# A change to a kernel

A Trainium2 kernel in Tile. Each change is traced through the code before it is run; then its result is given, and at the end why.

## The inputs

The reference program's inputs, by name, type and shape:

~~~text
x: float32 [1, 384, 384, 128]
L0_conv_norm_g: float32 [128]
L0_conv_norm_b: float32 [128]
L0_conv_Wa: float32 [128, 128]
L0_conv_ba: float32 [128]
L0_conv_Wb: float32 [128, 128]
L0_conv_bb: float32 [128]
L0_conv_Wga: float32 [128, 128]
L0_conv_bga: float32 [128]
L0_conv_Wgb: float32 [128, 128]
L0_conv_bgb: float32 [128]
L0_conv_Wo: float32 [128, 128]
L0_conv_bo: float32 [128]
L0_conv_Wgo: float32 [128, 128]
L0_conv_bgo: float32 [128]
L0_conv_normo_g: float32 [128]
L0_conv_normo_b: float32 [128]
L1_conv_W_left: float32 [128, 128]
L1_conv_b_left: float32 [128]
L1_conv_W_right: float32 [128, 128]
L1_conv_b_right: float32 [128]
L1_conv_W_gate: float32 [128, 128]
L1_conv_b_gate: float32 [128]
L1_conv_W_eq: float32 [128, 128]
L1_conv_b_eq: float32 [128]
L1_conv_W_out: float32 [128, 128]
L1_conv_b_out: float32 [128]
L1_conv_ln_scale: float32 [128]
L1_conv_ln_bias: float32 [128]
~~~

## The kernel

This version passes the check below.

~~~python
from contextlib import ExitStack
import concourse.bass as bass
import concourse.tile as tile
from concourse import mybir
from concourse.masks import make_identity
from concourse._compat import with_exitstack
FP = mybir.dt.float32
AF = mybir.ActivationFunctionType
ALU = mybir.AluOpType
AX = mybir.AxisListType
PSUM = bass.MemoryType.PSUM
DRAM = bass.MemoryType.DRAM
EPS = 1e-5
@with_exitstack
def kernel_body(ctx: ExitStack, tc: tile.TileContext, ins, out: bass.AP):
    nc = tc.nc
    ctx.enter_context(tc.manual_schedule())
    P = 128
    x = ins["x"][0]
    N, C = x.shape[1], x.shape[2]
    NB = N // P
    y_out = out[0]
    const = ctx.enter_context(tc.tile_pool(name="const", bufs=1))
    dram = ctx.enter_context(tc.tile_pool(name="dram", bufs=1, space=DRAM))
    A = dram.tile([P, N, N], FP, tag="A", name="A")
    B = dram.tile([P, N, N], FP, tag="B", name="B")
    G = dram.tile([N, N, C], FP, tag="G", name="G")
    Z = dram.tile([N, N, C], FP, tag="Z", name="Z")
    X = [dram.tile([P, P, N], FP, tag=f"X{q}", name=f"X{q}") for q in range(NB)]
    def ctile(shape, name):
        return const.tile(shape, FP, tag=name, name=name)
    ident = ctile([P, P], "ident")
    make_identity(nc, ident)
    center = ctile([P, P], "center")
    mhalf = ctile([P, 16], "mhalf")
    nc.gpsimd.memset(mhalf, -0.5)
    def column(name, q=None):
        t = ctile([P, 1], "c_" + name)
        (q or nc.sync).dma_start(out=t, in_=ins[name].rearrange("(c o) -> c o", o=1))
        return t
    def rows(name, q=None):
        t = ctile([P, C], "r_" + name)
        (q or nc.sync).dma_start(out=t, in_=ins[name].partition_broadcast(P))
        return t
    def matrix(name):
        t = ctile([P, P], "m_" + name)
        nc.sync.dma_start(out=t, in_=ins[name])
        return t
    L0, L1 = "L0_conv_", "L1_conv_"
    wT, bcol = {}, {}
    w_o0 = ctile([P, P], "w_o0")
    nb_w, ob_w = ctile([P, P], "nb_w"), ctile([P, P], "ob_w")
    def over(t, n):
        return t[:, None, :].to_broadcast([P, n, C])
    CG, CX, CT, BR = 64, 16, 4, 32
    TS = CX // CT
    NT = NB * (N // CX)
    with tc.tile_pool(name="wprep", bufs=6) as wp, tc.tile_pool(name="p1x", bufs=4) as px, tc.tile_pool(name="p1s", bufs=3) as ps, tc.tile_pool(
        name="p1o", bufs=2
    ) as po, tc.tile_pool(name="p1t", bufs=2, space=PSUM) as ppt, tc.tile_pool(
        name="p1p", bufs=6, space=PSUM
    ) as ppp:
        tiles, turned, bts, gated, b_out_of = {}, {}, {}, {}, []
        def place(n):
            rb, c = divmod(n, N // CX)
            return rb * P, c * CX
        def fetch(n, parts=1):
            if n >= NT:
                return
            r0, c0 = place(n)
            xt = px.tile([P, CX, C], FP, tag="xt", name=f"xt_{n}")
            for k in range(0, CX, CX // parts):
                nc.sync.dma_start(
                    out=xt[:, k : k + CX // parts, :], in_=x[r0 : r0 + P, c0 + k : c0 + k + CX // parts, :]
                )
            tiles[n] = {
                "x": xt,
                "st": ps.tile([P, CX, 6], FP, tag="st", name=f"st_{n}"),
                "mv": ps.tile([P, CX, 2], FP, tag="mv", name=f"mv_{n}"),
                "rstd": ps.tile([P, CX], FP, tag="rstd", name=f"rstd_{n}"),
                "off": ps.tile([P, CX], FP, tag="off", name=f"off_{n}"),
            }
        def statistics(n, t):
            if n >= NT:
                return
            for c in range(t * CT, (t + 1) * CT):
                nc.vector.bn_stats(tiles[n]["st"][:, c, :], tiles[n]["x"][:, c, :])
                nc.vector.bn_aggr(tiles[n]["mv"][:, c, :], tiles[n]["st"][:, c, :])
        def norm_factors(n, c0=0, c1=CX):
            if n >= NT:
                return
            mv, rstd, off = (tiles[n][k][:, c0:c1] for k in ("mv", "rstd", "off"))
            nc.gpsimd.tensor_scalar(rstd, mv[:, :, 1], EPS, None, ALU.add)
            nc.gpsimd.tensor_tensor(rstd, rstd, mhalf[:, 0 : c1 - c0], ALU.pow)
            nc.gpsimd.tensor_tensor(off, mv[:, :, 0], rstd, ALU.mult)
            nc.gpsimd.tensor_scalar(off, off, -1.0, None, ALU.mult)
            if c0 == 0:
                tiles[n]["zn"] = px.tile([P, CX, C], FP, tag="zn", name=f"zn_{n}", bufs=2)
        def normalise(n, t, cs=range(CT)):
            if n >= NT:
                return
            g = tiles[n]
            for c in (t * CT + k for k in cs):
                nc.scalar.activation(
                    g["zn"][:, c, :], g["x"][:, c, :], AF.Identity,
                    bias=g["off"][:, c : c + 1], scale=g["rstd"][:, c : c + 1],
                )
        def residual(n):
            if n >= NT:
                return
            r0, c0 = place(n)
            zb = po.tile([P, CX, C], FP, tag="zb", name=f"zb_{n}")
            nc.gpsimd.tensor_tensor(zb, tiles[n]["x"], over(b_out, CX), ALU.add)
            nc.gpsimd.dma_start(out=Z[r0 : r0 + P, c0 : c0 + CX, :], in_=zb)
        def turn(s):
            n, t = divmod(s, TS)
            if n >= NT:
                return
            ptr = ppt.tile([P, CT, P], FP, tag="ptr", name=f"ptr_{s}")
            for c in range(CT):
                nc.tensor.transpose(ptr[:, c, :], tiles[n]["zn"][:, t * CT + c, :], ident)
            turned[s] = ptr
        def turned_out(s):
            if s // TS >= NT:
                return
            zT = ps.tile([P, CT, P], FP, tag="zT", name=f"zT_{s}")
            nc.scalar.copy(zT, turned[s])
            turned[s] = zT
        def gate(s):
            n, t = divmod(s, TS)
            gs = gated.pop(s)
            gt = tiles[n]["gt"]
            nc.scalar.activation(gt[:, t * CT : (t + 1) * CT, :], gs, AF.Sigmoid)
            if t == TS - 1:
                r0, c0 = place(n)
                nc.gpsimd.dma_start(out=G[r0 : r0 + P, c0 : c0 + CX, :], in_=gt)
                tiles.pop(n - 1, None)
        def step(s):
            n, t = divmod(s, TS)
            r0, c0 = place(n)
            if t == 0:
                fetch(n + 3)
                if n:
                    norm_factors(n + 1)
                tiles[n]["at"] = po.tile([P, CX, P], FP, tag="at", name=f"at_{n}")
                tiles[n]["gt"] = po.tile([P, CX, C], FP, tag="gt", name=f"gt_{n}")
                if c0 % CG == 0:
                    bts[n // (CG // CX)] = po.tile([P, P, CG], FP, tag="bt", name=f"bt_{n}")
            at, bt = tiles[n]["at"], bts[n // (CG // CX)]
            k0 = c0 % CG + t * CT
            zT = turned.pop(s)
            ahead = (n + 1, t - 1) if t else (n, TS - 1)
            def proj(k):
                pk = ppp.tile([P, CT, P], FP, tag="pk", name=f"p{k}_{s}")
                nc.tensor.matmul(pk, lhsT=wT[k], rhs=zT, start=True, stop=True)
                return pk
            def sigmoid(k, pg):
                sg = ps.tile([P, CT, P], FP, tag="sg", name=f"sg{k}_{s}")
                nc.scalar.activation(sg, pg, AF.Sigmoid, bias=bcol["g" + k])
                return sg
            if n == 0:
                statistics(1, t)
                norm_factors(1, t * CT, t * CT + CT)
            statistics(n + 2, t)
            pga, pa = proj("ga"), proj("a")
            sga = sigmoid("a", pga)
            if s:
                gate(s - 1)
            normalise(*ahead, range(CT // 2))
            nc.vector.scalar_tensor_tensor(
                at[:, t * CT : (t + 1) * CT, :], pa, bcol["a"], sga, ALU.add, ALU.mult
            )
            if t == TS - 1:
                nc.gpsimd.dma_start(out=A[:, c0 : c0 + CX, r0 : r0 + P], in_=at)
            pgb = proj("gb")
            sgb = sigmoid("b", pgb)
            turn(s + 1)
            turned_out(s + 1)
            normalise(*ahead, range(CT // 2, CT))
            pb = proj("b")
            nc.vector.scalar_tensor_tensor(
                bt[:, :, k0 : k0 + CT].rearrange("d r c -> d c r"), pb, bcol["b"], sgb, ALU.add, ALU.mult
            )
            pgo = ppp.tile([P, CT, C], FP, tag="pk", name=f"pgo_{s}")
            for c in range(CT):
                nc.tensor.matmul(pgo[:, c, :], lhsT=zT[:, c, :], rhs=wT["go"], start=True, stop=True)
            gs = ps.tile([P, CT, C], FP, tag="gs", name=f"gs_{s}")
            nc.vector.tensor_tensor(gs, pgo, over(gate_bias, CT), ALU.add)
            gated[s] = gs
            if n == 1 and t < 3:
                residual(t)
            if n > 1 and t == 1:
                residual(n + 1)
            if k0 + CT == CG:
                b_out_of.extend((bt, r0, c0 + CX - CG, k) for k in range(0, P, BR))
            if t == TS - 1:
                store_b(len(b_out_of) if n == NT - 1 else 1)
        def store_b(pieces):
            for bt, r0, k0, r in b_out_of[:pieces]:
                nc.sync.dma_start(out=B[:, r0 + r : r0 + r + BR, k0 : k0 + CG], in_=bt[:, r : r + BR, :])
            del b_out_of[:pieces]
        def weight(k, q):
            w = wp.tile([P, P], FP, tag="w", name="w_" + k)
            q.dma_start(out=w, in_=ins[L0 + "W" + k])
            wT[k] = w
        def prepare(k):
            both = ppp.tile([P, CT, P], FP, tag="pk", name="w_" + k)
            pt, pb = both[:, 0, :], both[:, 1, :]
            nc.tensor.transpose(pt, wT[k], ident)
            raw = wp.tile([P, P], FP, tag="raw", name="raw_" + k, bufs=2)
            nc.vector.tensor_copy(raw, pt)
            scaled = ctile([P, P], "wT_" + k)
            nc.vector.tensor_scalar(scaled, raw, og if k == "o" else ng, None, ALU.mult)
            if k in ("go", "o"):
                bias = o_bias if k == "o" else gate_bias
                nc.tensor.matmul(pb, lhsT=ob_w if k == "o" else nb_w, rhs=raw, start=True, stop=True)
                nc.vector.tensor_tensor(bias, pb, bias, ALU.add)
            else:
                nc.tensor.matmul(pb[:, 0:1], lhsT=raw, rhs=nb, start=True, stop=True)
                nc.vector.tensor_tensor(bcol[k], pb[:, 0:1], bcol[k], ALU.add)
            wT[k] = scaled
        fetch(0, TS)
        for k in ("ga", "a", "gb", "b", "go"):
            weight(k, nc.scalar)
        ng, nb = column(L0 + "norm_g"), column(L0 + "norm_b")
        for k in ("ga", "a", "gb", "b"):
            bcol[k] = column(L0 + "b" + k)
        fetch(1)
        gate_bias = rows(L0 + "bgo")
        fetch(2)
        b_out, b_off = rows(L1 + "b_out"), column(L1 + "b_out")
        og, ob, o_bias = column(L0 + "normo_g"), column(L0 + "normo_b"), rows(L0 + "bo")
        weight("o", nc.sync)
        w_left, w_eq, w_right, w_gate, w_out = (
            matrix(L1 + k) for k in ("W_left", "W_eq", "W_right", "W_gate", "W_out")
        )
        b_left, b_eq, b_right, b_gate = (column(L1 + k) for k in ("b_left", "b_eq", "b_right", "b_gate"))
        ln_s, ln_b = rows(L1 + "ln_scale"), rows(L1 + "ln_bias")
        prepare("ga")
        prepare("a")
        for t in range(TS):
            statistics(0, t)
            norm_factors(0, t * CT, t * CT + CT)
            if t < TS - 1:
                normalise(0, t)
            if t == 0:
                turn(0)
                turned_out(0)
                prepare("gb")
                prepare("b")
                nc.vector.tensor_copy(nb_w, nb.to_broadcast([P, P]))
            if t == 1:
                prepare("go")
        for s in range(NT * TS):
            step(s)
            if s == TS:
                nc.vector.tensor_copy(ob_w, ob.to_broadcast([P, P]))
                prepare("o")
                nc.vector.tensor_scalar(center, ident, -1.0 / C, None, ALU.add)
                pc = ppp.tile([P, CT, P], FP, tag="pk", name="pc")[:, 0, :]
                nc.tensor.matmul(pc, lhsT=center, rhs=wT["o"], start=True, stop=True)
                nc.vector.tensor_copy(w_o0, pc)
                nc.vector.tensor_copy(w_o0[0:1, :], o_bias[0:1, :])
                nc.vector.tensor_tensor(w_left, w_left, w_eq, ALU.add)
                nc.vector.tensor_tensor(b_left, b_left, b_eq, ALU.add)
                nc.vector.tensor_scalar(b_right, b_right, float(N), None, ALU.mult)
                nc.vector.tensor_scalar(b_off, b_off, -1.0, None, ALU.mult)
        gate(NT * TS - 1)
    def by_third(t):
        return t.rearrange("i (q p) -> i q p", q=NB)
    sums = ctx.enter_context(tc.tile_pool(name="sums", bufs=1, reuse_waits="tile"))
    x0, s1, s2, rs0 = (sums.tile([P, NB, N], FP, tag=k, name=k) for k in ("x0", "s1", "s2", "rs0"))
    nc.gpsimd.memset(s1, 0.0)
    nc.gpsimd.memset(s2, 0.0)
    LAST, AHEAD, R = 8, 6, 4
    pl = ctx.enter_context(tc.tile_pool(name="p3l", bufs=3, reuse_waits="tile"))
    group = {}
    def load(u):
        if u % R:
            return
        xr = pl.tile([P, R, N], FP, tag="xr", name=f"xr_{u}")
        zr = pl.tile([P, R, NB, C], FP, tag="zr", name=f"zr_{u}")
        gr = pl.tile([P, R, NB, C], FP, tag="gr", name=f"gr_{u}")
        u1 = u % P
        nc.sync.dma_start(out=xr, in_=X[u // P][:, u1 : u1 + R, :])
        nc.sync.dma_start(out=gr, in_=G[u : u + R].rearrange("i (p q) c -> p i q c", q=NB))
        nc.sync.dma_start(out=zr, in_=Z[u : u + R].rearrange("i (p q) c -> p i q c", q=NB))
        g = {"x": xr, "z": zr, "g": gr}
        g["total"] = pl.tile([P, R], FP, tag="total", name=f"total_{u}", bufs=4)
        g["right"] = pl.tile([P, R], FP, tag="right", name=f"right_{u}", bufs=4)
        group[u // R] = g
    def deviation(ib, bank):
        def work(k):
            return sums.tile([P, N], FP, tag="w" + k, name=f"{k}_{ib}")
        v, t, r, sg, sd = (work(k) for k in ("v", "t", "r", "sg", "sd"))
        nc.scalar.activation(t, s1[:, ib, :], AF.Square, scale=1.0 / C)
        yield
        nc.vector.scalar_tensor_tensor(v, s2[:, ib, :], 1.0 / C, t, ALU.mult, ALU.subtract)
        nc.vector.tensor_scalar(v, v, 0.0, EPS, ALU.max, ALU.add)
        nc.scalar.activation(sg, v, AF.Sqrt)
        yield
        nc.vector.reciprocal(r, sg)
        yield
        nc.scalar.activation(t, r, AF.Square)
        nc.vector.scalar_tensor_tensor(t, t, -0.5, v, ALU.mult, ALU.mult)
        yield
        nc.vector.scalar_tensor_tensor(r, t, 1.5, r, ALU.add, ALU.mult)
        yield
        nc.vector.tensor_tensor(sd, v, r, ALU.mult)
        nc.sync.dma_start(out=X[ib][0], in_=sd)
        yield
        yield
        pr = bank(ib)
        for q in range(NB):
            nc.tensor.transpose(pr[:, q * P : (q + 1) * P], r[:, q * P : (q + 1) * P], ident)
        nc.scalar.copy(rs0[:, :, ib * P : (ib + 1) * P], pr.rearrange("p (q i) -> p q i", q=NB))
    def advance(g, n=1):
        for _ in range(n):
            next(g, None)
    with tc.tile_pool(name="p2", bufs=LAST, reuse_waits="tile") as p2, tc.tile_pool(
        name="p2s", bufs=12, reuse_waits="tile"
    ) as p2s, tc.tile_pool(name="p2p", bufs=5, space=PSUM, reuse_waits="tile") as pp2, tc.tile_pool(
        name="p2q", bufs=2, space=PSUM, reuse_waits="tile"
    ) as pq2, tc.tile_pool(name="p2t", bufs=1, space=PSUM, reuse_waits="tile") as pt2:
        factors, squares = {}, []
        def fetch(d):
            if d >= C:
                return
            ad = p2.tile([P, NB, N], FP, tag="ad", name=f"ad_{d}")
            bd = p2.tile([P, NB, N], FP, tag="bd", name=f"bd_{d}")
            nc.sync.dma_start(out=ad, in_=A[d].rearrange("(q p) i -> p q i", p=P))
            nc.sync.dma_start(out=bd, in_=B[d].rearrange("(q p) k -> p q k", p=P))
            factors[d] = ad, bd
        def add_squares():
            while squares:
                sq, ib = squares.pop()
                nc.vector.tensor_tensor(s2[:, ib, :], sq, s2[:, ib, :], ALU.add)
        def product(d, ib):
            ad, bd = factors[d]
            pm = pp2.tile([P, N], FP, tag="pm", name=f"pm_{d}_{ib}")
            for q in range(NB):
                nc.tensor.matmul(
                    pm, lhsT=ad[:, q, ib * P : (ib + 1) * P], rhs=bd[:, q, :],
                    start=(q == 0), stop=(q == NB - 1),
                )
            if d == 0:
                nc.scalar.copy(by_third(x0[:, ib, :]), pm.rearrange("i (p q) -> i q p", q=NB))
                return
            xd = p2s.tile([P, N], FP, tag="xd", name=f"xd_{d}_{ib}")
            nc.vector.tensor_tensor(
                by_third(xd), pm.rearrange("i (p q) -> i q p", q=NB), by_third(x0[:, ib, :]), ALU.subtract
            )
            add_squares()
            sq = pq2.tile([P, N], FP, tag="sq", name=f"sq_{d}_{ib}")
            nc.scalar.activation(sq, xd, AF.Square)
            squares.append((sq, ib))
            nc.gpsimd.tensor_tensor(s1[:, ib, :], s1[:, ib, :], xd, ALU.add)
            nc.sync.dma_start(out=X[ib][d], in_=xd)
        for d in range(AHEAD):
            fetch(d)
        for d in range(C - LAST):
            fetch(d + AHEAD)
            for ib in range(NB):
                product(d, ib)
        for d in range(C - LAST + AHEAD, C):
            fetch(d)
        behind = None
        for ib in range(NB):
            if ib == NB - 1:
                load(0)
                load(R)
            for d in range(C - LAST, C):
                product(d, ib)
                if behind:
                    advance(behind)
            add_squares()
            behind = deviation(
                ib, lambda b: pt2.tile([P, N], FP, tag="pr", name=f"pr_{b}")
                if b < NB - 1 else pp.tile([P, N], FP, tag="ptr", name="pr_last")
            )
        advance(behind, 2)
    with tc.tile_pool(name="p3s", bufs=4, reuse_waits="tile") as ps, tc.tile_pool(
        name="p3g", bufs=4, reuse_waits="tile"
    ) as pg3, tc.tile_pool(name="p3y", bufs=2, space=PSUM, reuse_waits="tile") as pyp, tc.tile_pool(
        name="p3p", bufs=1, space=PSUM, reuse_waits="tile"
    ) as pp:
        pairs, hs, wos = {}, {}, {}
        def of(u):
            return group[u // R], u % R
        def turn(u):
            g, i = of(u)
            ptr = pp.tile([P, N], FP, tag="ptr", name=f"ptr3_{u}")
            for q in range(NB):
                nc.tensor.transpose(ptr[:, q * P : (q + 1) * P], pairs[u][:, q, :], ident)
            pairT = ps.tile([P, N], FP, tag="pairT", name=f"pairT_{u}")
            nc.scalar.activation(pairT, ptr, AF.Identity, bias=b_off, accum_out=g["total"][:, i : i + 1])
            hs[u] = pairT
        def out_weights(u):
            g, i = of(u)
            w_o = ps.tile([P, P], FP, tag="w_o", name=f"w_o_{u}")
            nc.scalar.activation(w_o, w_out, AF.Copy, scale=g["right"][:, i : i + 1])
            wos[u] = w_o
        def gate_product(u):
            pleft, sg = hs[u]
            h = ps.tile([P, N], FP, tag="h", name=f"h_{u}", bufs=8)
            nc.vector.scalar_tensor_tensor(h, pleft, b_left, sg, ALU.add, ALU.mult)
            hs[u] = h
        def layer_1(u):
            g, i = of(u)
            if i == 0:
                g["res"] = pg3.tile([P, R, NB, C], FP, tag="res", name=f"res_{u}")
                g["st"] = pg3.tile([P, R, NB, 6], FP, tag="st3", name=f"st3_{u}")
                g["mv"] = pg3.tile([P, R, NB, 2], FP, tag="mv3", name=f"mv3_{u}")
            pf = pyp.tile([P, NB, C], FP, tag="pf", name=f"pf_{u}")
            h, w_o = hs.pop(u), wos.pop(u)
            for q in range(NB):
                nc.tensor.matmul(pf[:, q, :], lhsT=h[:, q * P : (q + 1) * P], rhs=w_o, start=True, stop=True)
            nc.vector.tensor_tensor(g["res"][:, i], pf, pairs.pop(u), ALU.add)
        def layer_0(u, v):
            now, past = 0 <= u < N, 0 <= v < N
            if now:
                g, i = of(u)
                py = pyp.tile([P, NB, C], FP, tag="py", name=f"py_{u}")
                for q in range(NB):
                    nc.tensor.matmul(
                        py[:, q, :], lhsT=g["x"][:, i, q * P : (q + 1) * P], rhs=w_o0, start=True, stop=True
                    )
                pairs[u] = ps.tile([P, NB, C], FP, tag="pair", name=f"pair_{u}", bufs=12)
            for q in range(NB):
                if now:
                    nc.vector.scalar_tensor_tensor(
                        py[:, q, :], py[:, q, :], rs0[:, q, u : u + 1], g["g"][:, i, q, :], ALU.mult, ALU.mult
                    )
                if past:
                    b, k = of(v)
                    nc.vector.bn_stats(b["st"][:, k, q, :], b["res"][:, k, q, :])
            if now:
                nc.vector.tensor_tensor(pairs[u], py, g["z"][:, i], ALU.add)
            if past:
                for q in range(NB):
                    nc.vector.bn_aggr(b["mv"][:, k, q, :], b["st"][:, k, q, :])
        def norm_factors(u):
            if u % R:
                return
            g, _ = of(u)
            rs = pg3.tile([P, R, NB], FP, tag="rs1", name=f"rs1_{u}")
            nc.gpsimd.tensor_scalar(rs, g["mv"][:, :, :, 1], EPS, None, ALU.add)
            nc.gpsimd.tensor_tensor(rs, rs, mhalf[:, 0 : R * NB].rearrange("p (r q) -> p r q", r=R), ALU.pow)
            off = pg3.tile([P, R, NB], FP, tag="off", name=f"off_{u}")
            nc.gpsimd.tensor_tensor(off, g["mv"][:, :, :, 0], rs, ALU.mult)
            nc.gpsimd.tensor_scalar(off, off, -1.0, None, ALU.mult)
            g["rs"], g["off"] = rs, off
        def normalise(u):
            g, i = of(u)
            for q in range(NB):
                nc.scalar.activation(
                    g["res"][:, i, q, :], g["res"][:, i, q, :], AF.Identity,
                    bias=g["off"][:, i, q : q + 1], scale=g["rs"][:, i, q : q + 1],
                )
        def project(u):
            pairT = hs[u]
            pleft = pyp.tile([P, N], FP, tag="pleft", name=f"pleft_{u}")
            nc.tensor.matmul(pleft, lhsT=w_left, rhs=pairT, start=True, stop=True)
            pg = pp.tile([P, 512], FP, tag="pg", name=f"pg_{u}")
            nc.tensor.matmul(pg[:, 0:N], lhsT=w_gate, rhs=pairT, start=True, stop=True)
            g = group.get(u // R - 1) if u % R == 0 else None
            if g:
                right(g, pg)
            sg = ps.tile([P, N], FP, tag="sg3", name=f"sg3_{u}")
            nc.scalar.activation(sg, pg[:, 0:N], AF.Sigmoid, bias=b_gate)
            if g:
                nc.scalar.activation(g["right"], pg[:, N : N + R], AF.Identity, bias=b_right)
            hs[u] = pleft, sg
        def right(g, pg):
            nc.tensor.matmul(pg[:, N : N + R], lhsT=w_right, rhs=g["total"], start=True, stop=True)
        def last_right(u):
            if u == N:
                g, pg = group[N // R - 1], pp.tile([P, 512], FP, tag="pg", name="pg_last")
                right(g, pg)
                nc.scalar.activation(g["right"], pg[:, N : N + R], AF.Identity, bias=b_right)
        def store(u):
            if u >= N - 2 * R:
                g, i = of(u)
                res = g["res"][:, i]
                nc.vector.tensor_tensor(res, res, over(ln_s, NB), ALU.mult)
                nc.vector.tensor_tensor(res, res, over(ln_b, NB), ALU.add)
                nc.sync.dma_start(out=y_out[u].rearrange("(p q) c -> p q c", q=NB), in_=res)
            elif u % R == 0:
                g = group.pop(u // R)
                res = g["res"].rearrange("p r q c -> p (r q) c")
                nc.gpsimd.tensor_tensor(res, res, over(ln_s, R * NB), ALU.mult)
                nc.gpsimd.tensor_tensor(res, res, over(ln_b, R * NB), ALU.add)
                nc.sync.dma_start(out=y_out[u : u + R].rearrange("i (p q) c -> p i q c", q=NB), in_=g["res"])
        stages = (
            (load, -2 * R), (gate_product, 3), (turn, 2), (out_weights, 7), (layer_1, 8), (layer_0, 0),
            (norm_factors, 12), (normalise, 13), (project, 2), (last_right, 2), (store, 17),
        )
        for u in range(N + stages[-1][1]):
            for stage, lag in stages:
                if stage is layer_0:
                    stage(u, u - 8)
                elif 0 <= u - lag < N or (stage is last_right and u - lag == N):
                    stage(u - lag)
            advance(behind)
_INS = ["x"] + [
    "L0_conv_" + k
    for k in (
        "norm_g norm_b Wa ba Wb bb Wga bga Wgb bgb Wo bo Wgo bgo normo_g normo_b".split()
    )
] + [
    "L1_conv_" + k
    for k in (
        "W_left b_left W_right b_right W_gate b_gate W_eq b_eq W_out b_out ln_scale ln_bias".split()
    )
]
_OUT = (1, 384, 384, 128)
def kernel(**inputs):
    import numpy as _np
    import concourse.bacc as _bacc
    import concourse.tile as _tile
    from concourse import mybir as _mybir
    from concourse.bass_utils import run_bass_kernel_spmd as _run
    nc = _bacc.Bacc("TRN2", target_bir_lowering=False, num_devices=1)
    arrays, args = {}, {}
    for name in _INS:
        a = _np.ascontiguousarray(inputs[name])
        arrays[f"in_{name}_dram"] = a
        args[name] = nc.dram_tensor(
            f"in_{name}_dram", a.shape, _mybir.dt.from_np(a.dtype), kind="ExternalInput"
        ).ap()
    out = nc.dram_tensor("out_0_dram", _OUT, FP, kind="ExternalOutput").ap()
    with _tile.TileContext(nc) as tc:
        kernel_body(tc, args, out)
    r = _run(nc, [arrays], core_ids=[0])
    return r.results[0]["out_0_dram"]
~~~

## The check

Each version is built for the chip and then run in the instruction-level simulator with its race detector on. The run must end, and the outputs must be finite and agree with the reference within bounds. A version can fail by a data race, a semaphore race, a deadlock, NaN or inf, wrong values, a read of memory that it has not written, or a refusal by the build. The simulator fills memory that was never written with NaN and refuses most reads of bytes that still belong to an earlier tile. Tile gives a tile its slot at its first write; tiles of one tag take their slots in the order in which the code first writes them, while other ready work may be reordered; a deadlock over slots is found when the kernel is built.

## Change 1, to the kernel above

~~~diff
--- before.py
+++ after.py
@@ -64,26 +64,29 @@
         def place(n):
             rb, c = divmod(n, N // CX)
             return rb * P, c * CX
-        def fetch(n, parts=1):
+        def fetch(n):
+            for _ in fetch_parts(n, 1):
+                pass
+        def fetch_parts(n, parts):
             if n >= NT:
                 return
             r0, c0 = place(n)
             xt = px.tile([P, CX, C], FP, tag="xt", name=f"xt_{n}")
+            tiles[n] = {
+                "x": xt,
+                "st": ps.tile([P, CX, 6], FP, tag="st", name=f"st_{n}", bufs=4),
+                "mv": ps.tile([P, CX, 2], FP, tag="mv", name=f"mv_{n}", bufs=4),
+                "rstd": ps.tile([P, CX], FP, tag="rstd", name=f"rstd_{n}", bufs=4),
+                "off": ps.tile([P, CX], FP, tag="off", name=f"off_{n}", bufs=4),
+            }
             for k in range(0, CX, CX // parts):
                 nc.sync.dma_start(
                     out=xt[:, k : k + CX // parts, :], in_=x[r0 : r0 + P, c0 + k : c0 + k + CX // parts, :]
                 )
-            tiles[n] = {
-                "x": xt,
-                "st": ps.tile([P, CX, 6], FP, tag="st", name=f"st_{n}"),
-                "mv": ps.tile([P, CX, 2], FP, tag="mv", name=f"mv_{n}"),
-                "rstd": ps.tile([P, CX], FP, tag="rstd", name=f"rstd_{n}"),
-                "off": ps.tile([P, CX], FP, tag="off", name=f"off_{n}"),
-            }
-        def statistics(n, t):
-            if n >= NT:
-                return
-            for c in range(t * CT, (t + 1) * CT):
+                yield
+        def statistics(first, last):
+            for k in range(first, min(last, NT * CX)):
+                n, c = divmod(k, CX)
                 nc.vector.bn_stats(tiles[n]["st"][:, c, :], tiles[n]["x"][:, c, :])
                 nc.vector.bn_aggr(tiles[n]["mv"][:, c, :], tiles[n]["st"][:, c, :])
         def norm_factors(n, c0=0, c1=CX):
@@ -135,12 +138,20 @@
                 r0, c0 = place(n)
                 nc.gpsimd.dma_start(out=G[r0 : r0 + P, c0 : c0 + CX, :], in_=gt)
                 tiles.pop(n - 1, None)
+        CATCH_UP = 3 * TS
+        FIRST_FACTORS = {
+            0: ((1, 0, 4),), 1: ((1, 4, 8),), 2: ((1, 8, 12),), 3: ((1, 12, 16),),
+            4: ((2, 0, 4),), 5: ((2, 4, 12),), 6: ((2, 12, 16),), 7: ((3, 0, 8),), 9: ((3, 8, 16),),
+        }
+        FIRST_RESIDUALS = {3: 0, 7: 1, 8: 2, 10: 3}
+        def columns_ahead(s):
+            return CX + CT * s + 2 * min(max(s - TS, 0), 2 * TS)
         def step(s):
             n, t = divmod(s, TS)
             r0, c0 = place(n)
             if t == 0:
                 fetch(n + 3)
-                if n:
+                if s >= CATCH_UP:
                     norm_factors(n + 1)
                 tiles[n]["at"] = po.tile([P, CX, P], FP, tag="at", name=f"at_{n}")
                 tiles[n]["gt"] = po.tile([P, CX, C], FP, tag="gt", name=f"gt_{n}")
@@ -158,15 +169,15 @@
                 sg = ps.tile([P, CT, P], FP, tag="sg", name=f"sg{k}_{s}")
                 nc.scalar.activation(sg, pg, AF.Sigmoid, bias=bcol["g" + k])
                 return sg
-            if n == 0:
-                statistics(1, t)
-                norm_factors(1, t * CT, t * CT + CT)
-            statistics(n + 2, t)
+            statistics(columns_ahead(s), columns_ahead(s + 1))
+            for m, c0, c1 in FIRST_FACTORS.get(s, ()):
+                norm_factors(m, c0, c1)
             pga, pa = proj("ga"), proj("a")
             sga = sigmoid("a", pga)
             if s:
                 gate(s - 1)
-            normalise(*ahead, range(CT // 2))
+            if s >= CATCH_UP:
+                normalise(*ahead, range(CT // 2))
             nc.vector.scalar_tensor_tensor(
                 at[:, t * CT : (t + 1) * CT, :], pa, bcol["a"], sga, ALU.add, ALU.mult
             )
@@ -176,7 +187,9 @@
             sgb = sigmoid("b", pgb)
             turn(s + 1)
             turned_out(s + 1)
-            normalise(*ahead, range(CT // 2, CT))
+            if s == 0:
+                normalise(0, 2)
+            normalise(*ahead, range(CT // 2 if s >= CATCH_UP else 0, CT))
             pb = proj("b")
             nc.vector.scalar_tensor_tensor(
                 bt[:, :, k0 : k0 + CT].rearrange("d r c -> d c r"), pb, bcol["b"], sgb, ALU.add, ALU.mult
@@ -187,9 +200,10 @@
             gs = ps.tile([P, CT, C], FP, tag="gs", name=f"gs_{s}")
             nc.vector.tensor_tensor(gs, pgo, over(gate_bias, CT), ALU.add)
             gated[s] = gs
-            if n == 1 and t < 3:
-                residual(t)
-            if n > 1 and t == 1:
+            if s < CATCH_UP:
+                if s in FIRST_RESIDUALS:
+                    residual(FIRST_RESIDUALS[s])
+            elif t == 1:
                 residual(n + 1)
             if k0 + CT == CG:
                 b_out_of.extend((bt, r0, c0 + CX - CG, k) for k in range(0, P, BR))
@@ -210,23 +224,49 @@
             raw = wp.tile([P, P], FP, tag="raw", name="raw_" + k, bufs=2)
             nc.vector.tensor_copy(raw, pt)
             scaled = ctile([P, P], "wT_" + k)
-            nc.vector.tensor_scalar(scaled, raw, og if k == "o" else ng, None, ALU.mult)
-            if k in ("go", "o"):
-                bias = o_bias if k == "o" else gate_bias
-                nc.tensor.matmul(pb, lhsT=ob_w if k == "o" else nb_w, rhs=raw, start=True, stop=True)
-                nc.vector.tensor_tensor(bias, pb, bias, ALU.add)
+            nc.vector.tensor_scalar(scaled, raw, ng, None, ALU.mult)
+            if k == "go":
+                nc.tensor.matmul(pb, lhsT=nb_w, rhs=raw, start=True, stop=True)
+                nc.vector.tensor_tensor(gate_bias, pb, gate_bias, ALU.add)
             else:
                 nc.tensor.matmul(pb[:, 0:1], lhsT=raw, rhs=nb, start=True, stop=True)
                 nc.vector.tensor_tensor(bcol[k], pb[:, 0:1], bcol[k], ALU.add)
             wT[k] = scaled
-        fetch(0, TS)
+        def last_weights():
+            nc.vector.tensor_copy(ob_w, ob.to_broadcast([P, P]))
+            nc.vector.tensor_scalar(center, ident, -1.0 / C, None, ALU.add)
+            pt = ppp.tile([P, CT, P], FP, tag="pk", name="pt_o")[:, 0, :]
+            nc.tensor.transpose(pt, wT["o"], ident)
+            raw, scaled = (wp.tile([P, P], FP, tag="raw", name=k + "_o", bufs=2) for k in ("raw", "scaled"))
+            nc.vector.tensor_copy(raw, pt)
+            nc.vector.tensor_scalar(scaled, pt, og, None, ALU.mult)
+            yield
+            nc.vector.tensor_tensor(w_left, w_left, w_eq, ALU.add)
+            nc.vector.tensor_tensor(b_left, b_left, b_eq, ALU.add)
+            yield
+            both = ppp.tile([P, CT, P], FP, tag="pk", name="both_o")
+            nc.tensor.matmul(both[:, 0, :], lhsT=center, rhs=scaled, start=True, stop=True)
+            nc.tensor.matmul(both[:, 1, :], lhsT=ob_w, rhs=raw, start=True, stop=True)
+            nc.vector.tensor_scalar(b_right, b_right, float(N), None, ALU.mult)
+            nc.vector.tensor_scalar(b_off, b_off, -1.0, None, ALU.mult)
+            nc.vector.tensor_copy(w_o0, both[:, 0, :])
+            nc.vector.tensor_tensor(o_bias, both[:, 1, :], o_bias, ALU.add)
+            nc.vector.tensor_copy(w_o0[0:1, :], o_bias[0:1, :])
+        warm = wp.tile([P, 16], FP, tag="warm", name="warm", bufs=1)
+        x_parts = fetch_parts(0, TS)
+        next(x_parts)
         for k in ("ga", "a", "gb", "b", "go"):
             weight(k, nc.scalar)
+        nc.scalar.activation(warm, mhalf, AF.Sigmoid)
         ng, nb = column(L0 + "norm_g"), column(L0 + "norm_b")
         for k in ("ga", "a", "gb", "b"):
             bcol[k] = column(L0 + "b" + k)
+            if k in ("a", "b"):
+                next(x_parts)
+        for _ in x_parts:
+            pass
+        gate_bias = rows(L0 + "bgo")
         fetch(1)
-        gate_bias = rows(L0 + "bgo")
         fetch(2)
         b_out, b_off = rows(L1 + "b_out"), column(L1 + "b_out")
         og, ob, o_bias = column(L0 + "normo_g"), column(L0 + "normo_b"), rows(L0 + "bo")
@@ -236,35 +276,28 @@
         )
         b_left, b_eq, b_right, b_gate = (column(L1 + k) for k in ("b_left", "b_eq", "b_right", "b_gate"))
         ln_s, ln_b = rows(L1 + "ln_scale"), rows(L1 + "ln_bias")
+        def first_quarter(t):
+            statistics(t * CT, t * CT + CT)
+            norm_factors(0, t * CT, t * CT + CT)
+        first_quarter(0)
+        normalise(0, 0)
         prepare("ga")
         prepare("a")
-        for t in range(TS):
-            statistics(0, t)
-            norm_factors(0, t * CT, t * CT + CT)
-            if t < TS - 1:
-                normalise(0, t)
-            if t == 0:
-                turn(0)
-                turned_out(0)
-                prepare("gb")
-                prepare("b")
-                nc.vector.tensor_copy(nb_w, nb.to_broadcast([P, P]))
-            if t == 1:
-                prepare("go")
+        turn(0)
+        turned_out(0)
+        first_quarter(1)
+        normalise(0, 1)
+        prepare("gb")
+        prepare("b")
+        first_quarter(2)
+        nc.vector.tensor_copy(nb_w, nb.to_broadcast([P, P]))
+        prepare("go")
+        first_quarter(3)
+        later = last_weights()
         for s in range(NT * TS):
             step(s)
-            if s == TS:
-                nc.vector.tensor_copy(ob_w, ob.to_broadcast([P, P]))
-                prepare("o")
-                nc.vector.tensor_scalar(center, ident, -1.0 / C, None, ALU.add)
-                pc = ppp.tile([P, CT, P], FP, tag="pk", name="pc")[:, 0, :]
-                nc.tensor.matmul(pc, lhsT=center, rhs=wT["o"], start=True, stop=True)
-                nc.vector.tensor_copy(w_o0, pc)
-                nc.vector.tensor_copy(w_o0[0:1, :], o_bias[0:1, :])
-                nc.vector.tensor_tensor(w_left, w_left, w_eq, ALU.add)
-                nc.vector.tensor_tensor(b_left, b_left, b_eq, ALU.add)
-                nc.vector.tensor_scalar(b_right, b_right, float(N), None, ALU.mult)
-                nc.vector.tensor_scalar(b_off, b_off, -1.0, None, ALU.mult)
+            if s >= CATCH_UP:
+                next(later, None)
         gate(NT * TS - 1)
     def by_third(t):
         return t.rearrange("i (q p) -> i q p", q=NB)
~~~

### Trace

1. Hunks in order.
- `fetch` becomes a wrapper over the generator `fetch_parts`. Tags `st`, `mv`, `rstd`, `off` get `bufs=4`, and `statistics` takes a global column range.
- `CATCH_UP`, `FIRST_FACTORS`, `FIRST_RESIDUALS` and `columns_ahead` are new. The first 12 steps use them for statistics, factors and residuals.
- In `step`, a loop `for m, c0, c1 in FIRST_FACTORS.get(s, ())` is added. The `normalise` calls move behind `turned_out` for s < 12.
- `prepare` loses its "o" case. `last_weights` takes it over in three pieces (tags `pk`, `raw`).
- The prologue gains a `warm` tile and spread x parts. `gate_bias` loads earlier and the quarters are reordered.

2. Constants: P=128, N=384, NB=3, CX=16, CT=4, TS=4, NT=3*24=72, 288 steps, `CATCH_UP`=12.

3. Do the x parts all get issued? `fetch_parts(0, TS)` yields after each of four DMAs. One `next` comes at the start, two in the `bcol` loop at "a" and "b", and the rest in `for _ in x_parts`. All four are issued, covering columns 0..15. For n >= NT the generator returns before its first yield, so `fetch` does nothing.

4. Is every statistic taken before its factor? `columns_ahead`: s=0:16, 1:20, 2:24, 3:28, 4:32, 5:38, 6:44, 7:50, 8:56, 9:62, 10:68, 11:74, 12:80, 13:84.
- s=0..3 finish tile 1 a quarter at a time, with factors (1,0,4) to (1,12,16).
- s=4 has columns 32..37 and factor 32..35. s=5 reaches 43 and needs 36..43. s=6 reaches 49 and needs 44..47.
- s=7 reaches 55 and needs 48..55. s=9 reaches 67 and needs 56..63.
- At s=12, `norm_factors(4)` needs 64..79, and s=11 ended at 79. From there the window is 16(n+2)+4t, four columns a step. The last trips are cut by `min(last, NT * CX)`.

Every factor has its input.

5. Are the x tiles present? Tile 3 is fetched at s=0 and first measured at s=6. Tile 4 is fetched at s=4 and measured from s=9. Tile 5 is fetched at s=8 and measured from s=12. `xt` has 4 slots: xt_4 needs xt_0, whose last reader `residual(0)` is at s=3. xt_5 (s=8) needs `residual(1)` at s=7 and `normalise(1,3)` at s=4. xt_6 (s=12) needs `residual(2)` and `normalise(2,3)`, both at s=8. There is no slot cycle.

6. Does `turn` read written `zn`? The prologue normalises (0,0) and (0,1). Step 0 does `turn(1)`, then normalises (0,2) and (0,3). Later steps normalise quarter s+3, while `turn(s+1)` reads a quarter at least two steps old. zn_3 is named at s=7 but first written at s=9. zn_1 has its last turn at s=6, so two slots suffice.

7. Is any residual lost or popped? 0, 1, 2, 3 come at s=3, 7, 8, 10, and then `residual(n + 1)` starts with 4 at s=13. `tiles.pop(0)` is at s=8 and `tiles.pop(1)` at s=12, after their residuals.

8. Does the new loop in `step` disturb anything by its names? The step begins with `r0, c0 = place(n)`. `k0 = c0 % CG + t * CT` is computed before the loop and is safe. The loop targets `m, c0, c1` are locals of the same function, so `c0` is overwritten whenever s is a key. Readers of `c0` after the loop are `out=A[:, c0 : c0 + CX, r0 : r0 + P]` at t == 3, and `b_out_of.extend((bt, r0, c0 + CX - CG, k) ...)` when k0 + CT == CG.

9. Running that by hand for r0=0:
- s=3: place(0) gives c0=0. `3: ((1, 12, 16),)` leaves c0=12. The store goes to A[:, 12:28, 0:128] in place of 0:16.
- s=7: place(1) gives c0=16. `7: ((3, 0, 8),)` leaves c0=0. The store goes to A[:, 0:16, 0:128] in place of 16:32.
- s=11: no key, c0=32, so A[:, 32:48, 0:128] is right.
- The B extension first fires at s=15, which is no key, so B is right. `gate` and `residual` have their own `c0`.

10. What covers A rows 0..31 for i in 0..127? The stores cover 0..15 (tile 1's data, over part of tile 0's) and 16..27 (tile 0's columns 4..15). Rows 28..31 receive nothing. Tiles with other rb write other i ranges, and later tiles of rb=0 start at 32. So A[:, 28:32, 0:128] is never written on any schedule, while rows 0..27 hold misplaced values.

11. Who reads it? Phase 2's `fetch(d)` loads `A[d].rearrange("(q p) i -> p q i", p=P)`, the whole plane. For q=0, partitions 28..31 and i 0..127 it reads those unwritten bytes, already at d=0. `product(0, 0)` then uses `ad[:, 0, 0:128]` as lhsT, and the contraction over partitions takes in partitions 28..31. NaN there would reach all of `pm` for ib=0, then `x0`, `s1`, `s2` and the output.

12. `last_weights` runs at s=12, 13, 14. `raw` and `scaled` take the two `raw` slots, free since raw_b and raw_go ended. `both` holds two single matmuls with start=True in one bank. The Trainium skill's "PSUM — Partial Sum Buffer" says such a start clears bits, not data, so region 0 survives. `w_o0` is copied first, then `o_bias`, then row 0, giving the old values. VectorE reads one PSUM operand in each instruction, which is legal.

13. `warm` reads `mhalf`, memset beforehand, and writes 16 floats that nothing reads. `nb_w` is written before `prepare("go")`, and `gate_bias` is loaded before it. On the queues, PE waits for DVE and ACT work issued earlier and no circle forms. The s=3 and s=7 stores overlap at rows 12..15 of one DRAM tile; Tile tracks write-after-write, so no race is claimed.

14. Weighing. The certain fault is the overwritten `c0`: A rows 28..31 are read in phase 2 without ever being written. It is met at the first load of A, ahead of any comparison of values. The misplaced rows would alone give wrong values, but later. Since the unwritten bytes are NaN-filled, the same fault may be reported as NaN at the matmul or copy. The root and first event is the unwritten read, so the forecast is that, with NaN as the nearest alternative.

Verdict before the run: it reads memory that it has not written, or goes out of bounds (chance of passing: 2 in 100).

### Result

The version produced NaN or inf.

~~~text
NonfiniteError: A_62 has 512 nan elements, 0.3472222222222222%
~~~

## Trying a fix

Steps 8 to 10 found it. The 512 NaN elements of `A_62` are the 4 rows 28..31 times 128 columns, and 0.3472222222222222% makes the whole 384 × 384, one plane of `A`. The repair must leave the step's `c0` intact.

~~~diff
--- before.py
+++ after.py
@@ -171,6 +171,6 @@
                 return sg
             statistics(columns_ahead(s), columns_ahead(s + 1))
-            for m, c0, c1 in FIRST_FACTORS.get(s, ()):
-                norm_factors(m, c0, c1)
+            for m, first, last in FIRST_FACTORS.get(s, ()):
+                norm_factors(m, first, last)
             pga, pa = proj("ga"), proj("a")
             sga = sigmoid("a", pga)
~~~

With `first` and `last` as loop names, `c0` stays 0 at s=3 and 16 at s=7, so both stores of `at` land in their own rows and `A` is fully written. Neither name is used elsewhere in `step`, and the arguments of `norm_factors` are unchanged. No tile or instruction is added. What remains is a second fault hidden by the first, in the four-slot tags or `last_weights`; a recount of factors, turns and residuals finds none. Chance of passing: 93 in 100.

The patched version passed the check.

The pass confirms that the rebound `c0` was the fault and that keeping it out of the loop targets is enough; the patched version was not run on a chip. The patch cures the fault by giving the targets names of their own. It adds no order and gives up neither an overlap nor any part of the change. The slot counts and `last_weights` passed with it, though no run tested either alone.

## Why change 1 failed

The deciding rule is Python scoping, read from the printed code: a loop's targets are locals of the enclosing function and keep their last values after the loop. The kernel before the change had the same store of `at`, but nothing between `r0, c0 = place(n)` and that store bound `c0` again. A chip would be harmed too: the code itself misplaces rows and leaves four rows with old DRAM bytes.

The trace in hindsight. The cause was right, the predicted kind of failure was not: the trace ranked an unwritten read first and NaN as the "nearest alternative", while the check reported NaN. Steps 8 to 10 decided it, and step 11 names the load.

Step 6 is false in "`turn(s+1)` reads a quarter at least two steps old": at s=1 `turn(2)` reads quarter 2, normalised at s=0 by `normalise(0, 2)`, one step old. Order still holds.

Step 14 rested on a guess about how the checker classes an unwritten DRAM read; the result shows that here it was reported as NaN.

To carry over. When a change adds a loop or an assignment to a function, compare each name that it binds with the names already bound there and follow every later use, here the `c0` in a DRAM store. Then tally the written index ranges for gaps.
